# A change to a kernel

A Trainium2 kernel in raw Bass. Each change is traced through the code before it is run; then its result is given, and at the end why.

## The inputs

From the reference program:

~~~python
kernel_name = 'mk_gnn_resnorm_d1_gnn_r32_58c10a'
_drawn_inputs = setup_inputs
def setup_inputs(seed: int=0):
    np.random.seed(seed)
    _w = jnp.asarray
    def _rec_inputs():
        import jax
        import jax.numpy as jnp
        _gk = jax.random.key(seed)
        x = -8.776e-05 + 1 * jax.random.normal(jax.random.fold_in(_gk, 1), (50000, 256), jnp.float32)
        src = jax.random.randint(jax.random.fold_in(_gk, 2), (25000,), 0, 50000, jnp.int32)
        dst = jnp.minimum((50000 * jax.random.uniform(jax.random.fold_in(_gk, 3), (25000,)) ** 2.0).astype(jnp.int32), 49999)
        _o = jnp.argsort(dst, stable=True)
        src = src[_o]
        dst = dst[_o]
        edge_attr_256 = 2.93046e-05 + 1.00006 * jax.random.normal(jax.random.fold_in(_gk, 11), (25000, 256), jnp.float32)
        return (x, src, dst, edge_attr_256)
    x, src, dst, edge_attr_256 = _rec_inputs()
    def _L0_gnn_setup():
        import jax, jax.numpy as jnp
        import numpy as np
        N, E, D = (625, 10000, 256)
        H, C = (8, 32)
        key = jax.random.key(seed)
        ks = jax.random.split(key, 12)
        s = 1.0 / np.sqrt(D)
        return {'x': jax.random.normal(ks[0], (N, D), jnp.float32), 'edge_index': jax.random.randint(ks[1], (2, E), 0, N, jnp.int64), 'edge_attr': jax.random.normal(ks[2], (E, D), jnp.float32), 'Wq': jax.random.normal(ks[3], (D, H * C), jnp.float32) * s, 'bq': jnp.zeros((H * C,), jnp.float32), 'Wk': jax.random.normal(ks[4], (D, H * C), jnp.float32) * s, 'bk': jnp.zeros((H * C,), jnp.float32), 'Wv': jax.random.normal(ks[5], (D, H * C), jnp.float32) * s, 'bv': jnp.zeros((H * C,), jnp.float32), 'We': jax.random.normal(ks[6], (D, H * C), jnp.float32) * s, 'Ws': jax.random.normal(ks[7], (D, H * C), jnp.float32) * s, 'bs': jnp.zeros((H * C,), jnp.float32)}
    _L0_gnn_all = _L0_gnn_setup()
    _L0_gnn_in = {k: v for k, v in _L0_gnn_all.items() if k in ('Wq', 'bq', 'Wk', 'bk', 'Wv', 'bv', 'We', 'Ws', 'bs')}
    del _L0_gnn_all
    return {'x': x, 'src': src, 'dst': dst, 'edge_attr_256': edge_attr_256, 'L0_gnn_Wq': _L0_gnn_in['Wq'], 'L0_gnn_bq': _L0_gnn_in['bq'], 'L0_gnn_Wk': _L0_gnn_in['Wk'], 'L0_gnn_bk': _L0_gnn_in['bk'], 'L0_gnn_Wv': _L0_gnn_in['Wv'], 'L0_gnn_bv': _L0_gnn_in['bv'], 'L0_gnn_We': _L0_gnn_in['We'], 'L0_gnn_Ws': _L0_gnn_in['Ws'], 'L0_gnn_bs': _L0_gnn_in['bs']}
def setup_inputs(seed=0):
    import zlib
    import numpy as np
    out = dict(_drawn_inputs(seed))
    spreads = {'L0_gnn_bq': (0.0, 0.67),
     'L0_gnn_bk': (0.0, 0.8),
     'L0_gnn_bv': (0.0, 0.1),
     'L0_gnn_bs': (0.0, 0.1)}
    factors = {}
    for name, (base, spread) in spreads.items():
        noise = np.random.default_rng([zlib.crc32(name.encode()), seed]).standard_normal(out[name].shape)
        drawn = base * np.exp(spread * noise) if base else spread * noise
        out[name] = jnp.asarray(drawn.astype(out[name].dtype))
    for name, factor in factors.items():
        out[name] = (out[name] * factor).astype(out[name].dtype)
    return out
~~~

## The kernel

This version passes the check below. Parts that the changes do not touch are left out, as marked.

~~~python
from contextlib import ExitStack
import numpy as np
import concourse.bass as bass
from concourse import mybir
P = 128
D = 256
KC = D // P
H = 8
C = D // H
N = 50000
E = 25000
NG = 4
EG = 4
NODE_GROUPS = -(-N // (P * NG))
EDGE_GROUPS = -(-E // (P * EG))
NP = NODE_GROUPS * P * NG
TILES = EDGE_GROUPS * EG
EP = TILES * P
ENTRIES = 2 * TILES
EB = 4
EW = ENTRIES // EB
HC = C + 1
Q = H * HC
DIRECT = 37
NEAR = DIRECT * 2 * EG
TOP_DMAS, ROW_DMAS = 2, 2
SKIP = float(1 << 20)
FAR = 1.5e38
EPS = 1e-5
TINY = 1e-16
# ... lines 31 to 37 stand in the diff
RMV = 3
RZ = 36
LAG = 8
FLAG_STEPS = 7
FRONT = 14
PER_SLOT = 4
SIGNALS = 12
SCATTER_FROM = 48
LATE = 11
SLOTS_FIRST = 7
FLAGS_FROM = 8
MARKS_FROM = 40
BOTH = 60
assert RZ % SIGNALS == 0 and EDGE_GROUPS % FLAG_STEPS == 0 and ENTRIES % EB == 0 and EW <= P
# ... lines 52 to 58 left out
def over(eng, sem, value):
    if value > 0:
        eng.wait_ge(sem, value)
# ... lines 62 to 65 left out
def build(nc, xt, xrows, et, slots, dst_row, flag_rows, cols, edge_ends, entry_cols, entry_row,
# ... lines 67 to 69 left out
    with ExitStack() as ctx:
        def sb(name, shape, dt=F32):
            return ctx.enter_context(nc.sbuf_tensor(name, shape, dt))
        def sem(name):
# ... lines 74 to 80 stand in the diff
        w_kv = [sb(f"w_kv{i}", [P, KC, 2 * D], F32R) for i in range(2)]
        w_q = [sb(f"w_q{i}", [P, KC, Q], F32R) for i in range(2)]
# ... lines 83 to 89 stand in the diff
        where = sb("where", [P, TILES], I32)
        xT = sb("xT", [P, RX, KC, NG, P])
        y = sb("y", [P, RY, NG, D])
# ... lines 93 to 101 left out
        sd = [sb(f"sd{i}", [P, 2 + RD, D], F32R) for i in range(2)]
        kv = sb("kv", [P, RK, 2 * H, HC])
        q = sb("q", [P, RQ, Q])
# ... lines 105 to 108 left out
        z_sb, zout = area[:, RV + RMV:RV + RMV + 2 * EG], area[:, RV + RMV + 2 * EG:]
        prod = sb("prod", [P, Q])
# ... lines 111 to 115 left out
        weight = sb("weight", [EG * H, P])
        upto = sb("upto", [EG * H, P])
        total = [sb(f"total{p}", [EG * H, P]) for p in range(2)]
# ... lines 119 to 126 stand in the diff
        rows_flat = rows_in[:].rearrange("p n i d -> p (n i d)")
        w_raw = rows_flat[:, 0:4 * KC * D].rearrange("p (c i d) -> p c i d", c=KC, i=4)
# ... lines 129 to 140 stand in the diff
        col_i, end_i, inner = marks[:, 0:2].bitcast(I32), marks[:, 2:4].bitcast(I32), marks[:, 4:7]
        ent_i = sb("ent_i", [EW, 3, EB], I32)
        ent_f = sb("ent_f", [EW, EB])
# ... lines 144 to 164 left out
        loaded_f = [sem(f"loaded_f{n}") for n in range(FLAG_STEPS)]
# ... lines 166 to 168 left out
        pool_const = sem("pool_const")
        step = sem("step")
# ... lines 171 to 177 stand in the diff
        biased = sem("biased")
        squared = sem("squared")
# ... lines 180 to 192 left out
        q_mm = sem("q_mm")
        kv_copied = sem("kv_copied")
        q_copied = sem("q_copied")
        v_ready = sem("v_ready")
        prod_ready = sem("prod_ready")
# ... lines 198 to 210 left out
        share_ready = sem("share_ready")
        mv_ready = sem("mv_ready")
        mv_high = sem("mv_high")
# ... lines 214 to 221 stand in the diff
        rows_ready = sem("rows_ready")
        scattered = [sem(f"scattered{r}") for r in range(SIGNALS)]
        tops_out = [sem(f"tops_out{p}") for p in range(2)]
        rows_out = [sem(f"rows_out{p}") for p in range(2)]
# ... lines 226 to 232 left out
        t_summed = sem("t_summed")
        t_var = sem("t_var")
# ... lines 235 to 241 stand in the diff
        def node_bank(p):
            return bank[(6, 7, 4, 5)[p % 4]] if p < FRONT else bank[6 + p % 2]
        out_groups = out.rearrange("(g p j) d -> g p j d", p=P, j=NG)
        bound_rows = bounds.ap().rearrange("(t r) w -> r t w", r=2)
        MARKS = 3 * EDGE_GROUPS
        TAIL = TILES + LAG - 3
        def entry_bank(b):
# ... lines 249 to 270 stand in the diff
            if p >= FRONT:
                n, m = 1 + (p - FRONT - FLAGS_FROM) // 4, (p - FRONT - MARKS_FROM) // 2
                if p % 4 == 0 and 1 <= n < FLAG_STEPS:
                    return [("flags", n)]
                return [("marks", m)] if p % 2 == 0 and 0 <= m < 3 else []
# ... lines 276 to 283 stand in the diff
            sp.dma_start(w_y[:], ws.rearrange("(c k) n -> k c n", k=P)).then_inc(loaded_y, 16)
            sp.dma_start(bias_s[:], bs.partition_broadcast(P)).then_inc(loaded_y, 16)
# ... lines 286 to 290 left out
            def load_rest(n):
# ... lines 292 to 297 left out
                if n == 2:
                    for i, b in enumerate((bk, bv, bq)):
                        sp.dma_start(bias_kvq[:, i * D:(i + 1) * D], b.partition_broadcast(P)).then_inc(loaded_w, 16)
# ... lines 301 to 308 left out
            def load_flags(n):
                span = slice(n * EDGE_GROUPS // FLAG_STEPS * P, (n + 1) * EDGE_GROUPS // FLAG_STEPS * P)
# ... lines 311 to 331 left out
            def load_e(m):
                if m * 2 < TILES:
# ... lines 334 to 348 left out
            def keep_rows(g):
                par = g % 2
                sp.wait_ge(z_copied, (g + 1) * EG)
                for i in range(2):
                    row = z_sb[i * (P - 1):i * (P - 1) + 1, par * EG:(par + 1) * EG, :]
                    if g >= DIRECT:
                        first = g * 2 * EG - (EB - 1) * EW + i
                        to = zrec[first:first + 2 * EG - 1:2, EB - 1, :]
                        sp.dma_start(to, row).then_inc(rows_out[par], 16)
                    else:
                        sp.dma_start(bound_rows[i:i + 1, g * EG:(g + 1) * EG, :], row).then_inc(rows_out[par], 16)
            def load_ends():
                for p in range(2):
                    sp.wait_ge(tops_out[p], 16 * TOP_DMAS * len(range(p, DIRECT + 1, 2)))
                    sp.wait_ge(rows_out[p], 16 * ROW_DMAS * len(range(p, DIRECT, 2)))
# ... lines 364 to 372 left out
            def edge_slot(s):
# ... lines 374 to 377 left out
                if 0 <= s + 1 < FLAG_STEPS - 1:
# ... lines 379 to 389 left out
                g = group_at(s, 7)
                if g is not None:
                    keep_tops(g)
                g = group_at(s, EG + LAG)
                if g is not None:
                    keep_rows(g)
                if s == DIRECT * EG + LAG + 2:
                    load_ends()
                for k in range(PER_SLOT):
                    p = pair_at(s, k)
                    if p is not None:
# ... lines 401 to 403 left out
            for p in range(FRONT):
                node_pair(p)
            for s in edge_slots:
                edge_slot(s)
            for p in range(2):
                sp.wait_ge(tops_out[p], 16 * TOP_DMAS * len(range(p, EDGE_GROUPS, 2)))
                sp.wait_ge(rows_out[p], 16 * ROW_DMAS * len(range(p, EDGE_GROUPS, 2)))
            for r in range(RY):
                sp.wait_ge(stored[r], 16 * len(range(r, NODE_GROUPS, RY)))
            for r in range(SIGNALS):
                sp.wait_ge(scattered[r], 16 * len(range(r, TILES, SIGNALS)))
            sp.wait_ge(t_out, 16 * EB)
        @block.gpsimd
        def _(pool):
            nc.gpsimd.memset(ident[:], 0.0).then_inc(pool_const, 1)
# ... lines 419 to 428 stand in the diff
                    pool.wait_ge(var_ready, u + 1)
                    nc.gpsimd.tensor_tensor(rstd[u % 3][:], var[u % 2][:], half[:], ALU.pow).then_inc(rstd_ready, 1)
            def gather(t):
                if not is_tile(t):
# ... lines 433 to 441 left out
            def root(g):
                pool.wait_ge(vare_ready, g + 1)
                nc.gpsimd.tensor_tensor(rstd2[g % 2][:], vare[:], half[:, 0:EG], ALU.pow).then_inc(rstd2_ready, 1)
            def scatter(t):
# ... lines 446 to 448 left out
                pool.wait_ge(rows_ready, t + 1)
# ... lines 450 to 454 left out
            def edge_slot(s):
                if s == -2:
# ... lines 457 to 463 stand in the diff
                if p is not None:
                    node_pair(p)
# ... lines 466 to 468 left out
                for k in range(3):
                    p = pair_at(s, k)
                    if p is not None:
                        node_pair(p)
            for p in range(FRONT):
                node_pair(p)
            for s in edge_slots:
# ... lines 476 to 485 left out
        def _(act):
            def cast_weights(n):
                parts, at_col, w = raw_weights[n]
                nc.scalar.copy(parts[0][:, :, at_col:at_col + D], w).then_inc(cast, 1)
            def cast_query():
                to = w_q[0][:].rearrange("p c (h e) -> p c h e", e=HC)
# ... lines 492 to 500 stand in the diff
                    return
                over(act, var_ready, u - 1)
                for kind, n in extra(p):
                    if kind == "weights":
                        act.wait_ge(prepped, 1)
# ... lines 506 to 513 stand in the diff
                    nc.scalar.activation(square[j % 2][:], y[:, u % RY, j, :], ACT.Square,
                                         accum_out=ssq[u % 2][:, j:j + 1]).then_inc(squared, 1)
            def high(t):
                if not is_tile(t):
# ... lines 518 to 520 left out
                over(act, z_mm, t - RD + 1)
                src, dst = t % 2, 2 + t % RD
                nc.scalar.copy(sd[0][:, src:dst + 1:dst - src, :],
                               turn_b[:].rearrange("p (i d) -> p i d", i=2)).then_inc(high_ready, 1)
            def high_e(m):
                if m * 2 >= TILES:
# ... lines 527 to 529 left out
                nc.scalar.copy(e_part[0][m % 2][:].rearrange("p j c e -> p (j c e)"), eT[m % 2][:]).then_inc(e_high, 1)
            def copy_kv(t):
                if not is_tile(t):
                    return
                act.wait_ge(kv_mm, t + 1)
# ... lines 535 to 546 stand in the diff
                act.wait_ge(below_ready, g + 1)
                over(act, weight_turned, g)
                nc.scalar.activation(weight[:], below[:], ACT.Exp, scale=SCALE).then_inc(weight_ready, 1)
            def high_mv(t):
                if not is_tile(t):
                    return
# ... lines 553 to 567 stand in the diff
                g, j = divmod(t, EG)
                act.wait_ge(offset_ready, g + 1)
                if t >= RZ:
                    act.wait_ge(scattered[t % SIGNALS], ((t - RZ) // SIGNALS + 1) * 16)
                nc.scalar.activation(zout[:, t % RZ, :], z_sb[:, t % (2 * EG), :], ACT.Identity,
# ... lines 573 to 579 stand in the diff
                    weigh(g)
                for at_slot, k in ((s - 1, 3), (s, 0)):
# ... lines 582 to 592 stand in the diff
                if s == TAIL + 2:
                    act.wait_ge(t_below, 1)
                    nc.scalar.activation(erun, epk, ACT.Exp, scale=SCALE).then_inc(t_p, 1)
                if pair_at(s, 2) is not None:
                    node_pair(pair_at(s, 2))
# ... lines 598 to 604 stand in the diff
        def _(dve):
            made = [0]
            def then(ins):
                made[0] += 1
# ... lines 609 to 615 stand in the diff
            then(nc.vector.tensor_reduce(mean[:, 0:KC], w_y[:], AX.X, ALU.add))
            then(nc.vector.tensor_reduce(mean[:, KC:], bias_s[:], AX.X, ALU.add))
            then(nc.vector.tensor_scalar(mean[:], mean[:], 1.0 / D, None, ALU.mult))
            for c in range(KC):
                then(nc.vector.tensor_scalar(w_y[:, c], w_y[:, c], mean[:, c:c + 1], None, ALU.subtract))
# ... lines 621 to 627 stand in the diff
                    nc.vector.tensor_copy(by_head[:, :, 0:C], heads(bias_kvq[:, 2 * D:]))
                if n == 1:
                    nc.vector.tensor_tensor(w_tmp.rearrange("p (c d) -> p c d", c=KC), w_raw[:, :, 2, :],
                                            bias_kvq[:, 0:D].unsqueeze(1).to_broadcast([P, KC, D]), ALU.mult)
                    then(nc.vector.tensor_tensor(b_tmp, bias_kvq[:, 2 * D:], bias_kvq[:, 0:D], ALU.mult))
# ... lines 633 to 639 stand in the diff
                hi, lo = (a[:, :, at_col:at_col + D] for a in parts)
                dve.wait_ge(cast, n + 1)
                nc.vector.tensor_tensor(lo, w, hi.bitcast(F32), ALU.subtract)
            def split_query():
                hi, lo = (a[:].rearrange("p c (h e) -> p c h e", e=HC) for a in w_q)
                dve.wait_ge(cast, CAST_QUERY)
                for c in range(KC):
                    nc.vector.tensor_tensor(lo[:, c, :, 0:C], heads(w_raw[:, c, 2, :]),
# ... lines 648 to 662 stand in the diff
                    nc.vector.tensor_tensor(inner[:, 0, :], col_i[:, 0, :], col_i[:, 1, :], ALU.is_equal)
                if n == 1:
                    nc.vector.tensor_tensor(inner[:, 1, :], col_i[:, 0, :], end_i[:, 0, :], ALU.is_equal)
                    then(nc.vector.tensor_tensor(inner[:, 2, :], col_i[:, 0, :], end_i[:, 1, :], ALU.is_equal))
                if n == 2:
                    then(nc.vector.tensor_tensor(inner[:, 0, :], inner[:, 0, :], inner[:, 1, :], ALU.max))
                    then(nc.vector.tensor_tensor(inner[:, 0, :], inner[:, 0, :], inner[:, 2, :], ALU.max))
                    then(nc.vector.scalar_tensor_tensor(out=where[:], in0=inner[:, 0, :], scalar=SKIP, in1=col_f[:],
                                                        op0=ALU.mult, op1=ALU.add))
            def flag_starts(n):
                dve.wait_ge(loaded_f[n], 16 * EG)
                groups = slice(n * EDGE_GROUPS // FLAG_STEPS, (n + 1) * EDGE_GROUPS // FLAG_STEPS)
                nc.vector.memset(at[:, groups, 0:1], -FAR)
                nc.vector.memset(at[:, groups, P:], -FAR)
                then(nc.vector.tensor_tensor(at[:, groups, 1:P], target[:, groups, 1:], target[:, groups, 0:P - 1],
                                             ALU.not_equal))
                then(nc.vector.tensor_scalar(at[:, groups, 1:P], at[:, groups, 1:P], -FAR, None, ALU.mult))
            def columns(n):
                dve.wait_ge(loaded_i, 16)
                then(nc.vector.tensor_copy(col_f[:], col_i[:, 0, :]))
# ... lines 683 to 689 stand in the diff
                    over(dve, stored[u % RY], u // RY * 16)
                dve.wait_ge(node_mm, p + 1)
                nc.vector.tensor_tensor(
                    y[:, u % RY, 2 * b:2 * b + 2, :],
                    node_bank(p)[:].rearrange("p (j d) -> p j d", j=2),
                    bias_s[:].unsqueeze(1).to_broadcast([P, 2, D]), ALU.add).then_inc(biased, 1)
            def variance(u):
                dve.wait_ge(squared, (u + 1) * NG)
                over(dve, rstd_ready, u - 1)
                nc.vector.tensor_scalar(var[u % 2][:], ssq[u % 2][:], 1.0 / D, EPS, ALU.mult,
                                        ALU.add).then_inc(var_ready, 1)
            def scale(u):
                dve.wait_ge(rstd_ready, u + 1)
                for j in range(NG):
                    ins = nc.vector.tensor_scalar(y[:, u % RY, j, :], y[:, u % RY, j, :], rstd[u % 3][:, j:j + 1],
                                                  None, ALU.mult)
                ins.then_inc(node_rows, 1)
            def node_pair(p):
                u, b = divmod(p, 2)
                if u < NODE_GROUPS:
                    add_bias(p)
                for kind, n in extra(p):
                    works[kind](n)
                if b == 0 and 1 <= u <= NODE_GROUPS:
                    variance(u - 1)
                if b == 1 and 2 <= u < NODE_GROUPS + 2:
                    scale(u - 2)
            def low(t):
                if not is_tile(t):
                    return
                dve.wait_ge(high_ready, t + 1)
                src, dst = t % 2, 2 + t % RD
                hi, lo = (a[:, src:dst + 1:dst - src, :] for a in sd)
                nc.vector.tensor_tensor(lo, turn_b[:].rearrange("p (i d) -> p i d", i=2), hi.bitcast(F32),
                                        ALU.subtract).then_inc(low_ready, 1)
            def low_e(m):
                if m * 2 >= TILES:
                    return
                dve.wait_ge(e_high, m + 1)
                nc.vector.tensor_tensor(e_part[1][m % 2][:].rearrange("p j c e -> p (j c e)"), eT[m % 2][:],
                                        e_part[0][m % 2][:].rearrange("p j c e -> p (j c e)").bitcast(F32),
                                        ALU.subtract).then_inc(e_low, 1)
            def values(t):
                if is_tile(t):
                    dve.wait_ge(kv_copied, t + 1)
                    over(dve, mv_ready, t - RV + 1)
                    nc.vector.tensor_tensor(heads(v[:, t % RV, :]), kv[:, t % RK, 0:H, 0:C], kv[:, t % RK, H:, 0:C],
                                            ALU.add).then_inc(v_ready, 1)
            def products(t):
                if is_tile(t):
                    dve.wait_ge(q_copied, t + 1)
                    over(dve, alpha_ready, t)
                    nc.vector.tensor_tensor(prod[:].rearrange("p (h e) -> p h e", e=HC), kv[:, t % RK, 0:H, :],
                                            q[:, t % RQ, :].rearrange("p (h e) -> p h e", e=HC),
                                            ALU.mult).then_inc(prod_ready, 1)
            def scores(t):
                if is_tile(t):
                    g, j = divmod(t, EG)
                    dve.wait_ge(prod_ready, t + 1)
                    if j == 0:
                        over(dve, alpha_turned, g - 1)
                    nc.vector.tensor_reduce(alpha[g % 2][:, j:EG * H:EG],
                                            prod[:].rearrange("p (h e) -> p h e", e=HC), AX.X,
                                            ALU.add).then_inc(alpha_ready, 1)
            def compare(t):
                if is_tile(t):
                    g, j = divmod(t, EG)
                    dve.wait_ge(dst_in[g % 2], (g // 2 + 1) * 16)
                    over(dve, z_mm, t - RSAME + 1)
                    nc.vector.tensor_scalar(same[:, t % RSAME, :], dst_all[g % 2][:, j * P:(j + 1) * P],
                                            col_f[:, t:t + 1], None, ALU.is_equal).then_inc(same_ready, 1)
            def maximum_before(g):
                dve.wait_ge(alpha_turned, g + 1)
                over(dve, peak_ready, g)
                nc.vector.tensor_tensor_scan(run[:], at[:, g, 0:P], aT_ps, -FAR, ALU.add, ALU.max).then_inc(run_ready, 1)
            def maximum_after(g):
# ... lines 766 to 768 left out
                nc.vector.tensor_tensor_scan(peak[g % 2][:, ::-1], at[:, g, 1:P + 1][:, ::-1], run[:, ::-1], -FAR,
                                             ALU.add, ALU.max).then_inc(peak_ready, 1)
            def shift(g):
                dve.wait_ge(peak_ready, g + 1)
                over(dve, weight_ready, g)
                nc.vector.tensor_tensor(below[:], aT_ps, peak[g % 2][:], ALU.subtract).then_inc(below_ready, 1)
            def sum_before(g):
# ... lines 776 to 778 left out
                nc.vector.tensor_tensor_scan(upto[:], keep[:], weight[:], 0.0, ALU.mult, ALU.add).then_inc(upto_ready, 1)
            def sum_after(g):
# ... lines 781 to 783 left out
                nc.vector.tensor_tensor_scan(total[g % 2][:, ::-1], at[:, g, 1:P + 1][:, ::-1], upto[:, ::-1], -FAR,
                                             ALU.add, ALU.max).then_inc(total_ready, 1)
            def keep_den(g):
                dve.wait_ge(weight_turned, g + 1)
                over(dve, rden_ready, g)
                nc.vector.tensor_scalar(den[:], total_ps, TINY, None, ALU.add).then_inc(den_kept, 1)
# ... lines 790 to 793 left out
            def share_out(g):
                dve.wait_ge(rden_ready, g + 1)
                over(dve, mv_ready, g * EG)
                nc.vector.tensor_tensor(share[:], weight_ps, rden[:], ALU.mult).then_inc(share_ready, 1)
            def messages(t):
                if is_tile(t):
                    g, j = divmod(t, EG)
# ... lines 801 to 804 left out
                    nc.vector.tensor_tensor(heads(mv[:, t % RMV, :]), heads(v[:, t % RV, :]),
                                            wide(share[:, j:EG * H:EG], C), ALU.mult).then_inc(mv_ready, 1)
            def low_mv(t):
                if is_tile(t):
                    dve.wait_ge(mv_high, t + 1)
# ... lines 810 to 834 stand in the diff
            def t_then(ins):
                t_made[0] += 1
                ins.then_inc(t_step, 1)
                dve.wait_ge(t_step, t_made[0])
            def mark_entries():
# ... lines 840 to 850 left out
                t_then(nc.vector.tensor_scalar(eflag[:, 1:ENTRIES], eflag[:, 1:ENTRIES], -FAR, None, ALU.mult))
# ... lines 852 to 854 left out
                t_then(nc.vector.scalar_tensor_tensor(out=egoto[:], in0=enext[:], scalar=SKIP, in1=ent_f[:],
                                                      op0=ALU.mult, op1=ALU.add))
                for i in range(EB):
                    ins = nc.vector.tensor_scalar(esame[i], erow_i[0:EW, :], ent_f[:, i:i + 1], None, ALU.is_equal)
                t_then(ins)
            def entry_step(n):
                if n == 0:
# ... lines 862 to 864 left out
                    t_then(nc.vector.tensor_tensor_scan(erun, eflag[:, 0:ENTRIES], epk, -FAR, ALU.add, ALU.max))
                if n == 1:
                    t_then(nc.vector.tensor_tensor_scan(epeak[:, ::-1], eflag[:, 1:][:, ::-1], erun[:, ::-1], -FAR,
                                                        ALU.add, ALU.max))
                    nc.vector.tensor_tensor(epk, epk, epeak, ALU.subtract).then_inc(t_below, 1)
                    t_then(nc.vector.tensor_tensor(etot, etot, ekeep, ALU.mult))
                if n == 2:
                    dve.wait_ge(t_p, 1)
                    t_then(nc.vector.tensor_tensor(etot, etot, erun, ALU.mult))
                    t_then(nc.vector.tensor_tensor_scan(eupto, egoes, etot, 0.0, ALU.mult, ALU.add))
                if n == 3:
# ... lines 876 to 890 stand in the diff
                if scan is not None:
                    maximum_after(scan)
                if sums is not None:
                    sum_after(sums)
                if den_g is not None:
                    invert(den_g)
                if norm is not None:
                    variance_of(norm)
                products(s - 1)
                if scan is not None:
                    shift(scan)
                if den_g is not None:
                    share_out(den_g)
# ... lines 904 to 906 left out
                if pair_at(s, 0) is not None:
                    node_pair(pair_at(s, 0))
# ... lines 909 to 917 stand in the diff
                    mark_entries()
                if 0 <= s - TAIL < 4:
                    entry_step(s - TAIL)
                for k in (1, 2):
                    if pair_at(s, k) is not None:
                        node_pair(pair_at(s, k))
            for p in range(FRONT):
                node_pair(p)
            for s in edge_slots:
                edge_slot(s)
            dve.wait_ge(t_turned, 1)
            t_then(nc.vector.tensor_scalar(eden[:], small_b[0:EW, EB * H:2 * EB * H], TINY, None, ALU.add))
            t_then(nc.vector.reciprocal(erden[:], eden[:]))
            t_then(nc.vector.tensor_tensor(eshare[:], small_b[0:EW, 0:EB * H], erden[:], ALU.mult))
            for b in range(EB):
                if b == EB - 1:
                    for p in range(2):
                        dve.wait_ge(rows_out[p], 16 * ROW_DMAS * len(range(p, EDGE_GROUPS, 2)))
                nc.vector.tensor_tensor(heads(emv[:, b, :]), heads(zrec[:, b, :]),
                                        wide(eshare[:, b * H:(b + 1) * H], C), ALU.mult).then_inc(t_mv, 1)
            for b in range(EB):
                dve.wait_ge(t_summed, b + 1)
                ins = nc.vector.bn_stats(estats[:, b, :], entry_bank(b))
            t_then(ins)
            for b in range(EB):
                ins = nc.vector.bn_aggr(emoments[:, b, :], estats[:, b, :])
            t_then(ins)
            nc.vector.tensor_scalar(evar[:], emoments[:, :, 1], EPS, None, ALU.add).then_inc(t_var, 1)
            dve.wait_ge(t_rstd, 1)
            for b in range(EB):
                ins = nc.vector.tensor_scalar(ez[:, b, :], entry_bank(b), emoments[:, b, 0:1], erstd[:, b:b + 1],
                                              ALU.subtract, ALU.mult)
                ins.then_inc(t_rows, 1)
        @block.tensor
        def _(pe):
            pe.wait_ge(consts, 1)
            def node_pair(p):
                u, b = divmod(p, 2)
# ... lines 956 to 958 left out
                over(pe, biased, p - 3 if p < FRONT else p - 1)
                for i in range(2):
                    for c in range(KC):
                        ins = nc.tensor.matmul(node_bank(p)[:, i * D:(i + 1) * D],
                                               xT[:, u % RX, c, 2 * b + i, :], w_y[:, c, :],
                                               start=(c == 0), stop=(c == KC - 1))
                ins.then_inc(node_mm, 1)
            def turn(t):
                if not is_tile(t):
# ... lines 968 to 970 left out
                for i in range(2):
                    for c in range(KC):
                        ins = nc.tensor.transpose(turn_b[:, (i * KC + c) * P:(i * KC + c + 1) * P],
                                                  rows_in[:, t % RIN, i, c * P:(c + 1) * P], ident[:])
                ins.then_inc(turned, 1)
            def product(to, rows, weights, first, last):
                terms = [(c, a, b) for c in range(KC) for a, b in ((0, 0), (0, 1), (1, 0))]
                for n, (c, a, b) in enumerate(terms):
                    ins = nc.tensor.matmul(to, rows[a][:, c * P:(c + 1) * P], weights[b][:, c, :],
                                           start=(first and n == 0), stop=(last and n == len(terms) - 1))
                return ins
            def aggregate(t):
                if not is_tile(t):
# ... lines 984 to 990 stand in the diff
                nc.tensor.matmul(z_bank(t), same[:, t % RSAME, :], mv_part[1][:, t % 2, :], start=False,
                                 stop=True).then_inc(z_mm, 1)
            def project_kv(t):
                if not is_tile(t):
# ... lines 995 to 997 left out
                product(kv_b[t % 2][:], [a[:, t % 2, :] for a in sd], w_kv, True, False)
                pe.wait_ge(e_low, t // 2 + 1)
                product(kv_b[t % 2][:, 0:D], [a[t // 2 % 2][:, t % 2].rearrange("p c e -> p (c e)") for a in e_part],
                        w_e, False, True).then_inc(kv_mm, 1)
# ... lines 1002 to 1010 stand in the diff
                nc.tensor.transpose(aT_ps, alpha[g % 2][:], ident[:]).then_inc(alpha_turned, 1)
            def turn_weights(g):
# ... lines 1013 to 1015 left out
                nc.tensor.transpose(weight_ps, weight[:], ident[0:EG * H, 0:EG * H])
                nc.tensor.transpose(total_ps, total[g % 2][:], ident[0:EG * H, 0:EG * H]).then_inc(weight_turned, 1)
            def edge_slot(s):
                def pair(place):
                    if pair_at(s, place) is not None:
# ... lines 1021 to 1023 left out
                aggregate(s - LAG)
# ... lines 1025 to 1028 left out
                for work, first in ((turn_alpha, 4), (turn_weights, 6)):
                    g = group_at(s, first)
                    if g is not None:
                        work(g)
# ... lines 1033 to 1041 stand in the diff
            for i, kept in enumerate((etot, epeak)):
                for b in range(EB):
                    ins = nc.tensor.transpose(small_b[0:EW, (i * EB + b) * H:(i * EB + b + 1) * H],
                                              kept[:, b * EW:(b + 1) * EW], ident[0:H, 0:H])
            ins.then_inc(t_turned, 1)
            pe.wait_ge(q_copied, TILES)
            pe.wait_ge(kv_copied, TILES)
            pe.wait_ge(low_ready, TILES)
            for i in range(EB):
                pe.wait_ge(t_mv, i + 1)
                for b in range(EB):
                    ins = nc.tensor.matmul(entry_bank(b), esame[i][:, b * EW:(b + 1) * EW],
                                           emv[:, i, :], start=(i == 0), stop=(i == EB - 1))
                    if i == EB - 1:
                        ins.then_inc(t_summed, 1)
    return nc
def kernel(x, src, dst, edge_attr_256, L0_gnn_Wq, L0_gnn_bq, L0_gnn_Wk, L0_gnn_bk, L0_gnn_Wv, L0_gnn_bv,
# ... lines 1059 to 1070 left out
    tiles = dp.reshape(TILES, P)
    nxt = np.concatenate([dp[1:], dp[-1:]]).reshape(TILES, P)
    entry = tiles[:, [0, P - 1]]
    other = np.stack([np.full(TILES, -1, dst.dtype), tiles[:, 0]], 1)
# ... lines 1075 to 1093 left out
    args = [nc.dram_tensor(f"{name}_dram", a.shape, mybir.dt.from_np(a.dtype), kind="ExternalInput").ap()
# ... lines 1095 to 1099 left out
~~~

## The check

Each version is built for the chip and then run in the instruction-level simulator with its race detector on. The run must end, and the outputs must be finite and agree with the reference within bounds. A version can fail by a data race, a semaphore race, a deadlock, NaN or inf, wrong values, a read of memory that it has not written, or a refusal by the build. The simulator fills memory that was never written with NaN and refuses most reads of bytes that still belong to an earlier tile.

## Change 1, to the kernel above

~~~diff
--- before.py
+++ after.py
@@ -31,7 +31,7 @@
 SCALE = float(C) ** -0.5
 RX, RY = 3, 5
 RIN = 6
-RQ, RK = 2, 2
+RQ, RK = 1, 2
 RD = 10
 RSAME = 10
 RV = 8
@@ -74,7 +74,6 @@
             return ctx.enter_context(nc.semaphore(name))
         bank = [ctx.enter_context(nc.psum_tensor(f"bank{i}", [P, 512], F32)) for i in range(8)]
         ident = sb("ident", [P, P])
-        ones = sb("ones", [P, P], BF16)
         half = sb("half", [P, NG])
         w_y = sb("w_y", [P, KC, D])
         w_s = [sb(f"w_s{i}", [P, KC, D], F32R) for i in range(2)]
@@ -83,7 +82,8 @@
         w_e = [sb(f"w_e{i}", [P, KC, D], F32R) for i in range(2)]
         aug = sb("aug", [P, KC * H])
         bias_s = sb("bias_s", [P, D])
-        bias3 = sb("bias3", [P, Q + D], BF16)
+        bias_q = sb("bias_q", [P, Q])
+        bias_z = sb("bias_z", [P, D])
         mean = sb("mean", [P, KC + 1])
         at = sb("at", [EG * H, EDGE_GROUPS, P + 1], BF16)
         col_f = sb("col_f", [P, TILES])
@@ -119,8 +119,9 @@
         den = sb("den", [P, EG * H])
         rden = sb("rden", [P, EG * H])
         share = sb("share", [P, EG * H])
-        stats = sb("stats", [P, 2 * EG, 6])
-        moments = [sb(f"moments{p}", [P, EG, 2]) for p in range(2)]
+        z_sum = sb("z_sum", [P, 2 * EG])
+        z_ssq = sb("z_ssq", [P, 2 * EG])
+        z_square = sb("z_square", [P, D])
         vare = sb("vare", [P, EG])
         rstd2 = [sb(f"rstd2{p}", [P, EG]) for p in range(2)]
         offset = [sb(f"offset{p}", [P, EG]) for p in range(2)]
@@ -129,12 +130,11 @@
         spare = rows_flat[:, 4 * KC * D:]
         w_tmp = spare[:, 0:KC * D]
         b_tmp = spare[:, KC * D:KC * D + D]
-        part = [spare[:, i * (Q + D) // 2:(i + 1) * (Q + D) // 2].bitcast(BF16) for i in range(2)]
         flat = area[:].rearrange("p n d -> p (n d)")
         late = flat[:, (RV + RMV + 2 * EG + LATE) * D:]
         target_row = late[0:EG * H, 0:EDGE_GROUPS * P].bitcast(I32)
         target = target_row.rearrange("p (g e) -> p g e", e=P)
-        bias_kvq, bias_all = flat[:, 0:3 * D], flat[:, 3 * D:4 * D + Q]
+        bias_kvq = flat[:, 0:3 * D]
         early = flat[:, (RV + RMV + 2 * EG) * D:]
         marks = early[:, 0:7 * TILES].rearrange("p (n t) -> p n t", t=TILES)
         assert 7 * TILES <= LATE * D
@@ -171,7 +171,6 @@
         consts = sem("consts")
         prepped = sem("prepped")
         cast = sem("cast")
-        left = sem("left")
         prepared = sem("prepared")
         x_in = [sem(f"x_in{r}") for r in range(RX)]
         node_mm = sem("node_mm")
@@ -214,8 +213,7 @@
         mv_low = sem("mv_low")
         z_mm = sem("z_mm")
         z_copied = sem("z_copied")
-        stats_ready = sem("stats_ready")
-        moments_ready = sem("moments_ready")
+        z_squared = sem("z_squared")
         vare_ready = sem("vare_ready")
         rstd2_ready = sem("rstd2_ready")
         offset_ready = sem("offset_ready")
@@ -235,7 +233,7 @@
         t_rstd = sem("t_rstd")
         t_rows = sem("t_rows")
         t_out = sem("t_out")
-        turn_b, kv_b, q_b, small_b = bank[0], bank[1:3], bank[3], bank[5]
+        turn_b, kv_b, small_b = bank[0], bank[1:3], bank[5]
         aT_ps = small_b[0:EG * H, 0:P]
         weight_ps = small_b[:, P:P + EG * H]
         total_ps = small_b[:, P + EG * H:P + 2 * EG * H]
@@ -249,22 +247,24 @@
             return (bank[0], bank[1], bank[2], bank[3])[b][0:EW, 0:D]
         def z_bank(t):
             return bank[4 + t % 2 * 2 if t >= BOTH else 4][:, 0:D]
+        def q_bank(t):
+            return bank[3 + t % 2 * 4 if t >= BOTH else 3][:, 0:Q]
         def is_tile(t):
             return 0 <= t < TILES
         def group_at(s, first):
             g, left_over = divmod(s - first, EG)
             return g if left_over == 0 and 0 <= g < EDGE_GROUPS else None
-        edge_slots = range(-2, TILES + LAG + 10)
+        edge_slots = range(-2, TILES + LAG + 11)
         PAIR_STEPS = 2 * NODE_GROUPS + 6
         def pair_at(s, place):
             p = FRONT + (s + 2) * PER_SLOT + place
             return p if s >= -2 and p < PAIR_STEPS else None
         def scattered_by(s):
-            return max(0, min(s - LAG - 6, (s - SCATTER_FROM + 1) * 5 // 4, TILES))
+            return max(0, min(s - LAG - 7, (s - SCATTER_FROM + 1) * 5 // 4, TILES))
         raw_weights = ((w_s, 0, w_y[:]), (w_kv, 0, w_raw[:, :, 0]), (w_kv, D, w_raw[:, :, 1]),
                        (w_e, 0, w_raw[:, :, 3]))
         extras = ([("prep", n) for n in range(3)] + [("weights", n) for n in range(len(raw_weights))] +
-                  [("query", 0)] + [("biases", n) for n in range(3)] + [("flags", 0), ("columns", 0), ("done", 0)])
+                  [("query", 0), ("done", 0), ("flags", 0), ("columns", 0)])
         CAST_QUERY = len(raw_weights) + 1
         EXTRAS_FROM = 7
         def extra(p):
@@ -276,8 +276,8 @@
             k = (p - EXTRAS_FROM) * 2
             return extras[k:k + 2] if k >= 0 else []
         assert EXTRAS_FROM + len(extras) / 2 <= FRONT
-        assert (MARKS_FROM + 6) / PER_SLOT < LAG + 6
-        assert FLAGS_FROM == 2 * PER_SLOT and FLAG_STEPS < LAG + 6 + LATE
+        assert (MARKS_FROM + 6) / PER_SLOT < LAG + 7
+        assert FLAGS_FROM == 2 * PER_SLOT and FLAG_STEPS < LAG + 7 + LATE
         block = ctx.enter_context(nc.Block())
         @block.sync
         def _(sp):
@@ -419,10 +419,9 @@
             pool.wait_ge(pool_const, 1)
             nc.gpsimd.affine_select(out=ident[:], in_=ident[:], compare_op=ALU.not_equal, fill=1.0, base=0,
                                     pattern=[[-1, P]], channel_multiplier=1).then_inc(pool_const, 1)
-            nc.gpsimd.memset(ones[:], 1.0).then_inc(pool_const, 1)
             nc.gpsimd.memset(half[:], -0.5).then_inc(pool_const, 1)
             nc.gpsimd.memset(kv[:, :, 0:H, C:], 1.0).then_inc(pool_const, 1)
-            pool.wait_ge(pool_const, 5)
+            pool.wait_ge(pool_const, 4)
             def node_pair(p):
                 u = p // 2 - 1
                 if p % 2 == 0 and 0 <= u < NODE_GROUPS:
@@ -457,7 +456,7 @@
                     pool.wait_ge(prepared, 1)
                     for t in range(RIN - 2):
                         gather(t)
-                g = group_at(s, LAG + EG)
+                g = group_at(s, LAG + EG + 1)
                 if g is not None:
                     root(g)
                 p = pair_at(s - 1, 3)
@@ -492,9 +491,6 @@
                 for c in range(KC):
                     nc.scalar.copy(to[:, c, :, 0:C], heads(w_raw[:, c, 2, :]))
                 nc.scalar.copy(to[:, :, :, C], aug[:].rearrange("p (c h) -> p c h", c=KC)).then_inc(cast, 1)
-            def cast_biases(i):
-                over(act, left, i)
-                nc.scalar.copy(part[i % 2], bias_all).then_inc(cast, 1)
             def node_pair(p):
                 u, b = divmod(p, 2)
                 if u >= NODE_GROUPS:
@@ -506,8 +502,6 @@
                         cast_weights(n)
                     if kind == "query":
                         cast_query()
-                    if kind == "biases":
-                        cast_biases(n)
                 act.wait_ge(biased, p + 1)
                 for j in (2 * b, 2 * b + 1):
                     over(act, squared, u * NG + j - 1)
@@ -535,12 +529,6 @@
                 over(act, prod_ready, t - RK + 1)
                 nc.scalar.copy(kv[:, t % RK, :, 0:C],
                                kv_b[t % 2][:].rearrange("p (h c) -> p h c", c=C)).then_inc(kv_copied, 1)
-            def copy_q(t):
-                if not is_tile(t):
-                    return
-                act.wait_ge(q_mm, t + 1)
-                over(act, prod_ready, t - RQ + 1)
-                nc.scalar.copy(q[:, t % RQ, :], q_b[:, 0:Q]).then_inc(q_copied, 1)
             def weigh(g):
                 over(act, upto_ready, g)
                 nc.scalar.activation(keep[:], at[:, g, 0:P], ACT.Exp).then_inc(keep_ready, 1)
@@ -553,15 +541,15 @@
                 act.wait_ge(mv_ready, t + 1)
                 over(act, z_mm, t - 1)
                 nc.scalar.copy(mv_part[0][:, t % 2, :], mv[:, t % RMV, :]).then_inc(mv_high, 1)
-            def copy_z(t):
+            def square_z(t):
                 if not is_tile(t):
                     return
-                g, j = divmod(t, EG)
-                act.wait_ge(z_mm, t + 1)
-                over(act, rows_ready, t - 2 * EG + 1)
-                if j == 0:
-                    over(act, rows_out[g % 2], g // 2 * 16 * ROW_DMAS)
-                nc.scalar.copy(z_sb[:, t % (2 * EG), :], z_bank(t)).then_inc(z_copied, 1)
+                act.wait_ge(z_copied, t + 1)
+                over(act, z_squared, t)
+                over(act, vare_ready, t // EG - 1)
+                at_col = slice(t % (2 * EG), t % (2 * EG) + 1)
+                nc.scalar.activation(z_square[:], z_sb[:, t % (2 * EG), :], ACT.Square, bias=z_sum[:, at_col],
+                                     scale=-float(D), accum_out=z_ssq[:, at_col]).then_inc(z_squared, 1)
             def normalise(t):
                 if not is_tile(t):
                     return
@@ -573,7 +561,6 @@
                                      bias=offset[g % 2][:, j:j + 1],
                                      scale=rstd2[g % 2][:, j:j + 1]).then_inc(rows_ready, 1)
             def edge_slot(s):
-                copy_q(s - 1)
                 high(s + 1)
                 g = group_at(s, 5)
                 if g is not None:
@@ -582,11 +569,11 @@
                     p = pair_at(at_slot, k)
                     if p is not None:
                         node_pair(p)
-                copy_z(s - LAG)
+                square_z(s - LAG - 1)
                 if s % 2 == 0:
                     high_e(s // 2 + 1)
                 high_mv(s - 7)
-                normalise(s - LAG - 6)
+                normalise(s - LAG - 7)
                 if pair_at(s, 1) is not None:
                     node_pair(pair_at(s, 1))
                 copy_kv(s)
@@ -598,7 +585,6 @@
             act.wait_ge(consts, 1)
             for p in range(FRONT):
                 node_pair(p)
-            act.wait_ge(prepared, 1)
             for s in edge_slots:
                 edge_slot(s)
         @block.vector
@@ -609,7 +595,7 @@
                 ins.then_inc(step, 1)
                 dve.wait_ge(step, made[0])
             dve.wait_ge(loaded_y, 16 * 2)
-            dve.wait_ge(pool_const, 5)
+            dve.wait_ge(pool_const, 4)
             for c in range(KC):
                 diag = w_y[:, c, c * P:(c + 1) * P]
                 then(nc.vector.tensor_tensor(diag, diag, ident[:], ALU.add))
@@ -621,7 +607,7 @@
             then(nc.vector.tensor_scalar(bias_s[:], bias_s[:], mean[:, KC:], None, ALU.subtract))
             nc.vector.engine_nop().then_inc(consts, 1)
             def prepare(n):
-                by_head = bias_all[:, 0:Q].rearrange("p (h e) -> p h e", e=HC)
+                by_head = bias_q[:].rearrange("p (h e) -> p h e", e=HC)
                 if n == 0:
                     dve.wait_ge(loaded_w, 16 * 7)
                     then(nc.vector.tensor_tensor(w_raw[:, :, 1, :], w_raw[:, :, 1, :], w_raw[:, :, 0, :], ALU.subtract))
@@ -633,7 +619,7 @@
                 if n == 2:
                     nc.vector.tensor_reduce(aug[:], w_tmp.rearrange("p (h c) -> p h c", c=C), AX.X, ALU.add)
                     nc.vector.tensor_reduce(by_head[:, :, C], heads(b_tmp), AX.X, ALU.add)
-                    then(nc.vector.tensor_tensor(bias_all[:, Q:], bias_s[:], bias_kvq[:, D:2 * D], ALU.add))
+                    then(nc.vector.tensor_tensor(bias_z[:], bias_s[:], bias_kvq[:, D:2 * D], ALU.add))
                     nc.vector.engine_nop().then_inc(prepped, 1)
             def split_weights(n):
                 parts, at_col, w = raw_weights[n]
@@ -648,15 +634,6 @@
                                             hi[:, c, :, 0:C].bitcast(F32), ALU.subtract)
                 nc.vector.tensor_tensor(lo[:, :, :, C], aug[:].rearrange("p (c h) -> p c h", c=KC),
                                         hi[:, :, :, C].bitcast(F32), ALU.subtract)
-            def split_biases(i):
-                dve.wait_ge(cast, CAST_QUERY + i + 1)
-                if i < 2:
-                    nc.vector.tensor_tensor(bias_all, bias_all, part[i % 2], ALU.subtract).then_inc(left, 1)
-                if i == 0:
-                    then(nc.vector.tensor_scalar(bias3[:], part[0], ident[:, 0:1], None, ALU.mult))
-                else:
-                    then(nc.vector.scalar_tensor_tensor(out=bias3[:], in0=part[i % 2], scalar=ident[:, i:i + 1],
-                                                        in1=bias3[:], op0=ALU.mult, op1=ALU.add))
             def mark_segments(n):
                 if n == 0:
                     dve.wait_ge(loaded_m, 16 * 3)
@@ -683,7 +660,7 @@
             def done(n):
                 nc.vector.engine_nop().then_inc(prepared, 1)
             works = {"prep": prepare, "weights": split_weights, "query": lambda n: split_query(),
-                     "biases": split_biases, "marks": mark_segments, "flags": flag_starts, "columns": columns, "done": done}
+                     "marks": mark_segments, "flags": flag_starts, "columns": columns, "done": done}
             def add_bias(p):
                 u, b = divmod(p, 2)
                 if b == 0:
@@ -810,25 +787,32 @@
                     over(dve, z_mm, t - 1)
                     nc.vector.tensor_tensor(mv_part[1][:, t % 2, :], mv[:, t % RMV, :],
                                             mv_part[0][:, t % 2, :].bitcast(F32), ALU.subtract).then_inc(mv_low, 1)
-            def spread(t):
+            def take_q(t):
                 if is_tile(t):
-                    dve.wait_ge(z_copied, t + 1)
-                    over(dve, moments_ready, t // EG - 1)
-                    nc.vector.bn_stats(stats[:, t % (2 * EG), :], z_sb[:, t % (2 * EG), :]).then_inc(stats_ready, 1)
-            def moments_of(g):
-                dve.wait_ge(stats_ready, (g + 1) * EG)
-                over(dve, offset_ready, g - 1)
-                for j in range(EG):
-                    ins = nc.vector.bn_aggr(moments[g % 2][:, j, :], stats[:, g % 2 * EG + j, :])
-                ins.then_inc(moments_ready, 1)
+                    dve.wait_ge(q_mm, t + 1)
+                    over(dve, prod_ready, t - RQ + 1)
+                    nc.vector.tensor_tensor(q[:, t % RQ, :], q_bank(t), bias_q[:], ALU.add).then_inc(q_copied, 1)
+            def take_z(t):
+                if is_tile(t):
+                    g, j = divmod(t, EG)
+                    dve.wait_ge(z_mm, t + 1)
+                    over(dve, rows_ready, t - 2 * EG + 1)
+                    if j == 0:
+                        over(dve, rows_out[g % 2], g // 2 * 16 * ROW_DMAS)
+                    at_col = slice(t % (2 * EG), t % (2 * EG) + 1)
+                    nc.vector.scalar_tensor_tensor(out=z_sb[:, t % (2 * EG), :], in0=z_bank(t), scalar=0.0, in1=bias_z[:],
+                                                   op0=ALU.add, op1=ALU.add,
+                                                   accum_out=z_sum[:, at_col]).then_inc(z_copied, 1)
             def variance_of(g):
-                dve.wait_ge(moments_ready, g + 1)
+                dve.wait_ge(z_squared, (g + 1) * EG)
                 over(dve, rstd2_ready, g)
-                nc.vector.tensor_scalar(vare[:], moments[g % 2][:, :, 1], EPS, None, ALU.add).then_inc(vare_ready, 1)
+                at_cols = slice(g % 2 * EG, (g % 2 + 1) * EG)
+                nc.vector.tensor_scalar(vare[:], z_ssq[:, at_cols], 1.0 / D ** 3, EPS, ALU.mult,
+                                        ALU.add).then_inc(vare_ready, 1)
             def offsets(g):
                 dve.wait_ge(rstd2_ready, g + 1)
                 over(dve, rows_ready, (g - 1) * EG)
-                nc.vector.scalar_tensor_tensor(out=offset[g % 2][:], in0=moments[g % 2][:, :, 0], scalar=-1.0,
+                nc.vector.scalar_tensor_tensor(out=offset[g % 2][:], in0=z_sum[:, g % 2 * EG:(g % 2 + 1) * EG], scalar=-1.0 / D,
                                                in1=rstd2[g % 2][:], op0=ALU.mult,
                                                op1=ALU.mult).then_inc(offset_ready, 1)
             t_made = [0]
@@ -876,15 +860,14 @@
                     nc.vector.tensor_tensor_scan(epeak[:, ::-1], eflag[:, 1:][:, ::-1], eupto[:, ::-1], -FAR,
                                                  ALU.add, ALU.max).then_inc(t_total, 1)
             def edge_slot(s):
-                scan, sums, den_g, norm = (group_at(s, k) for k in (5, 6, 7, LAG + 4))
+                scan, sums, den_g, norm = (group_at(s, k) for k in (5, 6, 7, LAG + 5))
+                take_q(s - 1)
                 if scan is not None:
                     maximum_before(scan)
                 if sums is not None:
                     sum_before(sums)
                 if den_g is not None:
                     keep_den(den_g)
-                if norm is not None:
-                    moments_of(norm)
                 values(s - 1)
                 if pair_at(s - 1, 3) is not None:
                     node_pair(pair_at(s - 1, 3))
@@ -909,9 +892,9 @@
                 compare(s)
                 if s % 2:
                     low_e((s + 1) // 2)
-                spread(s - LAG)
+                take_z(s - LAG)
                 low_mv(s - 7)
-                offset_g = group_at(s, LAG + 5)
+                offset_g = group_at(s, LAG + 6)
                 if offset_g is not None:
                     offsets(offset_g)
                 if s == MARKS:
@@ -984,7 +967,6 @@
                     return
                 over(pe, z_copied, t - 1 if t > BOTH else t)
                 product(z_bank(t), [a[:, 2 + t % RD, :] for a in sd], w_s, True, False)
-                nc.tensor.matmul(z_bank(t), ones[:], bias3[:, Q:], start=False, stop=False)
                 pe.wait_ge(same_ready, t + 1)
                 pe.wait_ge(mv_low, t + 1)
                 nc.tensor.matmul(z_bank(t), same[:, t % RSAME, :], mv_part[0][:, t % 2, :], start=False, stop=False)
@@ -1002,9 +984,8 @@
             def project_q(t):
                 if not is_tile(t):
                     return
-                over(pe, q_copied, t)
-                nc.tensor.matmul(q_b[:, 0:Q], ones[:], bias3[:, 0:Q], start=True, stop=False)
-                product(q_b[:, 0:Q], [a[:, 2 + t % RD, :] for a in sd], w_q, False, True).then_inc(q_mm, 1)
+                over(pe, q_copied, t - 1 if t > BOTH else t)
+                product(q_bank(t), [a[:, 2 + t % RD, :] for a in sd], w_q, True, True).then_inc(q_mm, 1)
             def turn_alpha(g):
                 pe.wait_ge(alpha_ready, (g + 1) * EG)
                 over(pe, share_ready, g)
@@ -1033,9 +1014,10 @@
                 pair(3)
             for p in range(FRONT):
                 node_pair(p)
-            pe.wait_ge(biased, FRONT)
-            pe.wait_ge(prepared, 1)
             for s in edge_slots:
+                if s == 0:
+                    pe.wait_ge(biased, FRONT)
+                    pe.wait_ge(prepared, 1)
                 edge_slot(s)
             pe.wait_ge(t_total, 1)
             pe.wait_ge(share_ready, EDGE_GROUPS)
~~~

### Trace

1. Hunks in order.
- `RQ` goes from 2 to 1, so `q` has one slot.
- `ones` and `bias3` are removed; `bias_q` [P,264] and `bias_z` [P,256] are added.
- `stats` and `moments` are replaced by `z_sum`, `z_ssq`, `z_square`.
- `part`, `bias_all` and sem `left` are removed; sem `z_squared` replaces two sems.
- `q_bank(t)` is bank 3, or bank 7 for odd t ≥ 60. The slots run one longer and `scattered_by` is one slot later.
- `extras` is now prep×3, weights×4, query, done, flags, columns.
- Pool: `pool_const` target 4; `root` moves to `LAG + EG + 1`.
- ACT: `cast_biases`, `copy_q` and `copy_z` are removed; `square_z` is added; `normalise` is one slot later; `act.wait_ge(prepared, 1)` is removed.
- DVE: `prepare` writes the new biases; `take_q` and `take_z` are added; `variance_of` and `offsets` read the new sums.
- PE: the bias matmuls are removed; the `biased` and `prepared` waits move under `s == 0`.

2. Sizes. NODE_GROUPS = ceil(50000/512) = 98, EDGE_GROUPS = 49, TILES = 196, PAIR_STEPS = 202. `pool_const` increments: ident memset, affine_select, half, kv = 4, matching both waits. SBUF bytes added: 1056 + 1024 + 1024 + 64 = 3168. Removed: 256 + 1040 + 192 + 64 + 1056 = 2608. Net growth is about 0.5 KiB, and the total cannot be formed.

3. Extras. With k = (p−7)·2: p=7 prep0,1; p=8 prep2, weights0; p=9 weights1,2; p=10 weights3, query; p=11 done, flags0; p=12 columns. The assert gives 7 + 5.5 ≤ 14. `done` raises `prepared` from `engine_nop` directly behind `split_query`, whose writes carry no semaphore. The Trainium skill, PSUM page, states that the VectorE queue is strict FIFO and that engine-attached updates fire on completion; the increment sits on an engine instruction. `prepared` no longer covers flags and columns. Their readers are DVE (`compare`, `mark_segments`, scans, behind `then`) and ACT `keep` at s ≥ 5, which by then has waited on `biased` of pairs after p=12.

4. Does removing `act.wait_ge(prepared, 1)` expose an early ACT write? It protected `area` aliases. ACT's remaining edge work at s=−2,−1 is `high(0)`, `high_e(0)` and node pairs. These write `sd` and `e_part`, which are separate tensors. `high(0)` reads `turn_b` after a turn of gathered rows, and gathers start after `pool.wait_ge(prepared, 1)`. Its own waits (518–520) are left out.

5. Does PE at s=−2,−1 without the two waits touch unsafe data? `aggregate(s − 8)`, `turn_alpha` and `turn_weights` have no tile or group there. Node pairs p=14..21 remain, beside `turn(0)` on the gathered rows: `over(pe, biased, p − 1)` for p=14 waits for 13. Bank 6 was last used by p=12, whose `add_bias` is increment 13. For p=15, wait 14 covers p=13 on bank 7. Banks 4 and 5 are first used for edges at s ≥ 4, after `biased ≥ 14` at s=0. The projection call indices (1025–1028) are left out; ACT's `copy_kv(s)` and the former `copy_q(s − 1)` place tile 0 no earlier than the weights wait needs, as far as printed.

6. One slot of `q`. `take_q(t)` waits `prod_ready ≥ t`, and `products(t−1)` was issued one slot earlier on DVE, so the wait is satisfiable and covers the last reader. `products(t)` waits `q_copied ≥ t+1`, raised by `take_q(t)` at the head of the same slot. `bias_q` is written in prep0 (columns 0:C) and prep2 (column C), and the later `then` covers both. One PSUM input and one SBUF input on DVE is legal.

7. Bank 7 shared with node pairs. The last real pair p=195 satisfies 14 + (s+2)·4 + place = 195, so s=43, place 1. The first `q_bank` on bank 7 is t=61, wait `q_copied ≥ 60`, that is `take_q(59)` at DVE slot 60, long after `add_bias(195)`. For t=60 the wait is 60, covering t=59 on bank 3. For t=62 the wait is 61, covering t=60 on bank 3. For t=63 the wait is 62, covering t=61 on bank 7. For t=195 the wait is 194, covering t=193. `start=True` now comes from `first=True`. The tail waits `q_copied ≥ TILES` before `entry_bank`.

8. `take_z(t)` at slot t+8. It waits `z_mm ≥ t+1` and `rows_ready ≥ t−7`. `normalise(t−8)` runs on ACT at slot t+7 and needs `offsets(g)` at DVE slot 4g+14. For t−8 = 4g that is slot t+6, earlier than t+8. The `rows_out` wait needs `keep_rows(g−2)` at SP slot 4g+4, which needs only earlier `z_copied`. `aggregate(t)` keeps its `z_copied` wait, so banks 4 and 6 stay guarded. No cycle appears here.

9. Who else reads `z_sum[:, t % 8]` before it is overwritten? `offsets` of tile t−8's group and `square_z(t−8)` do. `rows_ready ≥ t−7` means `normalise(t−8)` completed. It waited on `offset_ready` of that group and came after `square_z(t−8)` on ACT. Further, `offsets` waited on `rstd2_ready`, which came from `vare_ready`, which came from `z_squared ≥ (g+1)·4`. Both readers, and the read of `z_sb`, are ordered by that chain.

10. `square_z(t)` at ACT slot t+9. It waits `z_copied ≥ t+1` for `z_sb` and `z_sum`, `z_squared ≥ t` for the `z_square` rewrite, and `vare_ready ≥ g−1` for `variance_of(g−2)`, the last reader of the same `z_ssq` half. `variance_of(g)` at DVE slot 4g+13 needs `square_z(4g+3)` at ACT slot 4g+12, which needs `take_z` at slot 4g+11. `root(g)` is at pool slot 4g+13 and `offsets(g)` at 4g+14. The last group gives slots 205, 206, and `normalise(195)` at 210, inside `range(-2, 215)`. `scattered_by(214)` = min(199, 208, 196) = 196.

11. Values. Square(−D·z + sum) = D²(z − mean)²; summed and multiplied by 1/D³ this is the variance. `offset` = −sum/D · rstd = −mean·rstd. Magnitudes near 1e7 are finite in fp32. The biases enter once, in fp32: `bias_q` through `take_q`, and `bias_z` = `bias_s` + bv through `take_z`, so `keep_rows` still stores biased rows. Each `accum_out` column is used by one instruction per pass. The `z_sum` result needs the accumulator of `scalar_tensor_tensor` to add along the row from zero. The Trainium skill, VectorE page, describes an op writing out its accumulator as two instructions, but does not say which reduction this form applies.

12. Zout and marks. `normalise` first writes `zout` at slot 15; the marks steps sit at p = 54, 56, 58, slots 8 to 9, and the assert 46/4 < 15 holds. Moving later only widens the gap.

13. Weighing. Every printed wait is satisfiable and each new buffer has a writer ordered before its reader. The riskiest new access is the PE write of bank 7 from t=61, closed by `over(pe, q_copied, t - 1 if t > BOTH else t)`. The remaining exposure is the accumulator form in `take_z`, the SBUF margin, and the left-out PE slot order at s=−1. The printed lines show no fault, so the forecast is a pass.

Verdict before the run: it passes the check (chance of passing: 66 in 100).

### Result

The version passed the check. It also gave the right result on a Trainium2 chip.

## Why change 1 passed

A near version failed with a data race:

~~~text
PsumBankConflict: PSUM bank conflict (core 0): PE WRITE(bank5) and the earlier Activation WRITE(bank5) both use PSUM bank 5, partitions 0-31, and nothing orders them: the earlier instruction is Activation instruction #170 and engine PE is only synchronized with Activation instructions through #165.
Prior Instruction I-4304 : ACT Activation wait:S[z_squared]>=1 out=[dt.float32@bank5_set+256:[[512, 128], [1, 256]], dt.float32@z_ssq_set+1:[[8, 128], [1, 1]]] in=[dt.float32@area_set+3072:[[14080, 128], [1, 256]], dt.float32@z_sum_set+1:[[8, 128], [1, 1]], -256, 0] func=ActivationFunctionType.Square  update:S[z_squared]++1
[cut]
~~~

From that version to this one:

~~~diff
--- before.py
+++ after.py
@@ -122,4 +122,5 @@
         z_sum = sb("z_sum", [P, 2 * EG])
         z_ssq = sb("z_ssq", [P, 2 * EG])
+        z_square = sb("z_square", [P, D])
         vare = sb("vare", [P, EG])
         rstd2 = [sb(f"rstd2{p}", [P, EG]) for p in range(2)]
@@ -237,5 +238,4 @@
         weight_ps = small_b[:, P:P + EG * H]
         total_ps = small_b[:, P + EG * H:P + 2 * EG * H]
-        square_ps = small_b[:, 2 * P:2 * P + D]
         def node_bank(p):
             return bank[(6, 7, 4, 5)[p % 4]] if p < FRONT else bank[6 + p % 2]
@@ -549,5 +549,5 @@
                 over(act, vare_ready, t // EG - 1)
                 at_col = slice(t % (2 * EG), t % (2 * EG) + 1)
-                nc.scalar.activation(square_ps, z_sb[:, t % (2 * EG), :], ACT.Square, bias=z_sum[:, at_col],
+                nc.scalar.activation(z_square[:], z_sb[:, t % (2 * EG), :], ACT.Square, bias=z_sum[:, at_col],
                                      scale=-float(D), accum_out=z_ssq[:, at_col]).then_inc(z_squared, 1)
             def normalise(t):
~~~

The most fragile new access is the main output of `square_z`. Only `accum_out=z_ssq[:, at_col]` is used afterwards, but the squares still have to be written somewhere. Here they go to `z_square[:]`, a tensor of its own in SBUF. Only ScalarE touches it in the printed code, and `over(act, z_squared, t)` orders each rewrite after the previous one.

The near version wrote them to `square_ps = small_b[:, 2 * P:2 * P + D]`, columns 256 to 511 of bank 5. TensorE writes that bank too: `aT_ps` at columns 0 to 127 on partitions 0 to 31, `weight_ps` and `total_ps` at 128 to 191. The message names I-4304, the Square with `wait:S[z_squared]>=1` (tile 1) and output `bank5_set+256`, and states that PE is synchronized with Activation only through #165, short of #170. The PE instruction is cut off; by slot order it is likely a transpose of `turn_weights(1)`, into `weight_ps` or `total_ps`, which shares slot 10 with `square_z(1)`. No printed PE wait names `z_squared`.

The rule is in the message and in the Trainium skill, "PSUM — Partial Sum Buffer": two engines on one bank and quadrant at once collide even at disjoint columns. The near version on a chip: not run.

The other new PSUM use, bank 7 from t=61, is held by `over(pe, q_copied, t - 1 if t > BOTH else t)`.

The trace in hindsight. One detail of step 3 is false: the `engine_nop` of `done` does not stand directly behind `split_query`, since `variance(4)` at p=10 and `add_bias(11)` at p=11 lie between them; it still follows `split_query` on VectorE. Steps 7, 9 and 10 decided it. Step 7 closed bank 7: the last node pair, p=195, lies in slot 43, and t=61 waits for `q_copied ≥ 60`. Step 10 ordered the `z_square` rewrite by `z_squared ≥ t`, but did not note that its place in SBUF keeps ScalarE out of bank 5. Steps 4 and 5 rested on left-out lines, the waits of `high` and PE's projection indices. Step 3 also leaned on `flag_starts` and the loads it waits for, partly left out. The result settles the accumulator of `take_z`, in the simulator and on the chip run, and the SBUF fit; the detector found no race from the moved PE waits.

To carry over. When a change adds an activation kept only for its `accum_out`, check where the unused main output lands: free columns of a PSUM bank and quadrant that TensorE also writes need a wait between the two engines, while a private SBUF tensor needs only a wait or an explicit drain between its own rewrites. For a bank newly shared between phases, find the last slot of the old user and the wait that covers it.
